# A change to a kernel

A Trainium2 kernel in raw Bass. Each change is traced through the code before it is run; then its result is given, and at the end why.

## The inputs

From the reference program:

~~~python
kernel_name = 'mk_conv_attn_hybrid_d2_conv_nchw256_r2_65a750'
~~~

The reference program's inputs, by name, type and shape:

~~~text
x: float32 [8, 128, 32, 32]
L0_conv_w1: float32 [128, 128, 3, 3]
L0_conv_b1: float32 [128]
L0_conv_w2: float32 [72, 128, 3, 3]
L0_conv_b2: float32 [72]
L0_conv_wd: float32 [128, 128, 3, 3]
L1_attn_Wq: float32 [1024, 128]
L1_attn_Wk: float32 [128, 128]
L1_attn_Wv: float32 [128, 128]
L1_attn_Wo: float32 [128, 1024]
L1_ffn_W_gat: float32 [128, 16]
L1_ffn_att_src: float32 [4, 4]
L1_ffn_att_dst: float32 [4, 4]
L1_ffn_b_gat: float32 [16]
L1_ffn_ln_gamma: float32 [16]
L1_ffn_ln_beta: float32 [16]
L1_ffn_W1: float32 [4, 128, 256]
L1_ffn_b1: float32 [4, 256]
L1_ffn_W2: float32 [4, 256, 128]
L1_ffn_b2: float32 [4, 128]
L1_ffn_edge_index: int32 [2, 524288]
~~~

## The kernel

This version passes the check below. Parts that the changes do not touch are left out, as marked.

~~~python
import concourse.bass as bass
from concourse import mybir
from contextlib import ExitStack
ds = bass.ds
f32 = mybir.dt.float32
bf16 = mybir.dt.bfloat16
i32 = mybir.dt.int32
u32 = mybir.dt.uint32
ALU = mybir.AluOpType
ACT = mybir.ActivationFunctionType
AX = mybir.AxisListType
P = 128
B, C, WID = 8, 128, 32
HW = WID * WID
NT = HW // P
DG, TAPS = 4, 9
CG = C // DG
NOFF = 2 * DG * TAPS
PITCH = WID + 2
PADN = 1280
BASE = 2 * PITCH + 2
CORNER = (0, 1, PITCH, PITCH + 1)
FRONT = 40
TROWS = PADN + FRONT
HEADS = 8
NODES = B * HW
HI = NODES // P
M = NODES
E = 524288
EXP, HF, PAY, RES = 4, 16, 20, 24
NPOS = 66 * 8192
PCOLS = NPOS // P
ROW = 64
ROWBITS = 6
NCH = NPOS // (P * ROW)
NGRP = NODES // 512
NEG = -1e30
E_UNIT, E_CH = 8, 32
E_NU = E_CH // E_UNIT
C_CH, C_GK = 27, 8
C_NCH = -(-E // P // C_CH)
C_GRP = C_NCH // C_GK
C_GC = C_CH * C_GK
C_COLS = C_NCH * C_CH
C_HALVES = C_NCH * E_UNIT // E_CH // 2
class Chain:
    def __init__(self,eng,sem,per=0): self.eng,self.sem,self.per,self.n,self.base=eng,sem,per,0,0
    def body(self,i): self.base=i*self.per; self.n=0
    def end(self): assert self.n==self.per,(self.n,self.per)
    def mark(self,ins): self.n+=1; return ins.then_inc(self.sem,1)
    def sync(self): self.eng.wait_ge(self.sem,self.base+self.n)
    def __call__(self,ins): self.mark(ins); self.sync()
def conv_phase(nc,A,table,x_all,idx_all,w4_all,wdT,ident,dbg=None):
    with ExitStack() as ctx:
        sb=lambda n,s,d: ctx.enter_context(nc.sbuf_tensor(n,s,d))
        pb=lambda n,s,d: ctx.enter_context(nc.psum_tensor(n,s,d))
        sem=lambda n: ctx.enter_context(nc.semaphore("c_"+n))
        w1n=sb("w1n",[P,C*TAPS],f32); w2n=sb("w2n",[NOFF,C*TAPS],f32); wdn=sb("wdn",[P,C*TAPS],f32)
        w1T=sb("w1T",[P,TAPS,P],f32); w2T=sb("w2T",[P,TAPS,NOFF],f32)
        b1=sb("b1c",[P,1],f32); b2=sb("b2c",[P,NOFF],f32)
        gavg=sb("gavg",[P,P],f32)
        bst=sb("bst",[P,B,2,6],f32); mv=sb("mv",[P,B,2],f32)
        mean=sb("mean",[P,B],f32); rstd=sb("rstd",[P,B],f32); dev=sb("dev",[P,B],f32)
        xpad=sb("xpad",[P,2,PADN],f32); hpad=sb("hpad",[P,2,PADN],f32)
        off=sb("off",[NOFF,2,512],f32)
        Fs=sb("Fs",[P,2,10,P],f32)
        pxi=sb("pxi",[P,NT],i32); pyx=sb("pyx",[P,NT,2],f32); yi=sb("yi",[P,NT],i32); xi=sb("xi",[P,NT],i32)
        kyx=sb("kyx",[P,DG*TAPS,2],f32); kyi=sb("kyi",[P,TAPS],i32); kxi=sb("kxi",[P,TAPS],i32)
        gbase=sb("gbase",[P,DG],i32); gbf=sb("gbf",[P,DG],f32)
        basec=sb("basec",[P,NT,NOFF],f32)
        pos=sb("posyx",[P,NT,NOFF],f32); fli=sb("fli",[P,NT,NOFF],i32); fl=sb("fl",[P,NT,NOFF],f32); gt=sb("gt",[P,NT,NOFF],f32)
        whi=sb("whi",[P,NT,NOFF],f32); wlo=sb("wlo",[P,NT,NOFF],f32)
        ixf=sb("ixf",[P,NT,DG*TAPS],f32)
        tp=[pb(f"tp{i}",[P,4,P],f32) for i in range(3)]
        st_ps=pb("st_ps",[P,B],f32)
        c1=[pb(f"c1_{i}",[P,512],f32) for i in range(2)]
        c2=[pb(f"c2_{i}",[P,4,NOFF],f32) for i in range(2)]
        s_const=sem("const"); s_x=sem("x"); s_w=sem("w"); s_b=sem("b"); s_wt=sem("wt"); s_wt_ev=sem("wt_ev")
        s_mean=sem("mean_in"); s_gm=sem("group_mean"); s_var=sem("var_in"); s_gv=sem("group_var"); s_sq=sem("sqrt")
        s_pad=sem("padded"); s_zero=sem("zeroed"); s_c1=sem("conv1_done"); s_h=sem("hidden_ready"); s_c2=sem("conv2_done")
        ztile=sb("ztile",[P,FRONT*DG],f32); s_edge=sem("table_edges")
        s_off=sem("offsets_out"); s_ot=sem("offsets_transposed")
        s_c2r=sem("conv2_read"); s_F=sem("pixels_transposed"); s_Fe=sem("pixels_ready"); s_T=[sem(f"table_written{i}") for i in range(2)]
        s_ch=sem("dve_chain"); s_lp=sem("dve_loop_chain"); s_xfree=sem("xpad_free"); s_base=sem("base_ready"); s_pc=sem("pool_chain")
        T5=table.rearrange("(b rg) (j c) -> b rg j c",b=B,j=4)
        block=ctx.enter_context(nc.Block())
        @block.sync
        def _(sp):
            for b in range(B):
                sp.dma_start(x_all[:,b,:],A['x'][b].rearrange("c h w -> c (h w)")).then_inc(s_x,16)
            sp.dma_start(w1n[:,:],A['L0_conv_w1'].rearrange("o c a b -> o (c a b)")).then_inc(s_w,16)
            sp.dma_start(w2n[:,:],A['L0_conv_w2'].rearrange("o c a b -> o (c a b)")).then_inc(s_w,16)
            sp.dma_start(wdn[:,:],A['L0_conv_wd'].rearrange("o c a b -> o (c a b)")).then_inc(s_w,16)
            sp.dma_start(b1[:,:],A['L0_conv_b1'].rearrange("(p a) -> p a",a=1)).then_inc(s_b,16)
            sp.dma_start(b2[:,:],A['L0_conv_b2'].rearrange("(a n) -> a n",a=1).to_broadcast([P,NOFF])).then_inc(s_b,16)
            sp.wait_ge(s_zero,1)
            for b in range(B):
                for r0 in (0,PADN):
                    sp.dma_start(table[(b*TROWS+r0)*DG:(b*TROWS+r0+FRONT)*DG,:].rearrange("r c -> (r c)").rearrange("(p n) -> p n",p=P),ztile[:,:]).then_inc(s_edge,16)
            sp.wait_ge(s_edge,16*2*B)
            with sp.Fori(0,B//2) as it:
                for q in range(2):
                    b=it*2+q
                    sp.wait_ge(s_Fe,3*b+6)
                    for j in range(4):
                        o=FRONT-CORNER[j]
                        sp.dma_start(T5[ds(b,1),o*DG:(o+PADN)*DG,j,:].rearrange("b (p rg) c -> (b p) rg c",p=P),
                                     Fs[:,q].rearrange("p r (g c) -> p (r g) c",g=DG)).then_inc(s_T[q],16)
            for q in range(2): sp.wait_ge(s_T[q],16*4*B//2)
        @block.gpsimd
        def _(pool):
            pc=Chain(pool,s_pc)
            pc.mark(nc.gpsimd.memset(ident[:,:],0.0)); pc.mark(nc.gpsimd.memset(gavg[:,:],0.25))
            pc(nc.gpsimd.iota(pxi[:,:],pattern=[[P,NT]],base=0,channel_multiplier=1))
            nc.gpsimd.iota(kyi[:,:],pattern=[[1,3],[0,3]],base=-1,channel_multiplier=0)
            nc.gpsimd.iota(kxi[:,:],pattern=[[0,3],[1,3]],base=-1,channel_multiplier=0)
            nc.gpsimd.iota(gbase[:,:],pattern=[[1,DG]],base=DG*(BASE+FRONT),channel_multiplier=0).then_inc(s_const,1)
            nc.gpsimd.affine_select(out=ident[:,:],in_=ident[:,:],compare_op=ALU.not_equal,fill=1.0,base=0,pattern=[[-1,P]],channel_multiplier=1)
            pc(nc.gpsimd.affine_select(out=gavg[:,:],in_=gavg[:,:],compare_op=ALU.is_ge,fill=0.0,base=0,pattern=[[-4,32],[0,4]],channel_multiplier=1))
            nc.gpsimd.affine_select(out=gavg[:,:],in_=gavg[:,:],compare_op=ALU.is_ge,fill=0.0,base=3,pattern=[[4,32],[0,4]],channel_multiplier=-1).then_inc(s_const,1)
        def trs():
            for t in range(TAPS): yield w1n[:,t::TAPS],w1T[:,t,:],P
            for t in range(TAPS): yield w2n[:,t::TAPS],w2T[:,t,:],NOFF
            for t in range(TAPS): yield wdn[:,t::TAPS],wdT[:,t,:],P
        @block.tensor
        def _(pe):
            pe.wait_ge(s_const,2); pe.wait_ge(s_w,48)
            for n,(src,dst,m) in enumerate(trs()):
                if n>=3: pe.wait_ge(s_wt_ev,n-2)
                nc.tensor.transpose(tp[n%3][:,0,0:m],src,ident[0:m,0:m]).then_inc(s_wt,1)
            pe.wait_ge(s_mean,1)
            nc.tensor.matmul(st_ps[:,:],gavg[:,:],mean[:,:],start=True,stop=True).then_inc(s_gm,1)
            pe.wait_ge(s_var,1)
            nc.tensor.matmul(st_ps[:,:],gavg[:,:],dev[:,:],start=True,stop=True).then_inc(s_gv,1)
            pe.wait_ge(s_wt_ev,27)
            pe.sem_inc(s_c1,4); pe.sem_inc(s_F,6); pe.sem_inc(s_c2,4); pe.sem_inc(s_ot,2)
            with pe.Fori(0,B//2) as it:
                for q in range(2):
                    b=it*2+q
                    pe.wait_ge(s_pad,b+1)
                    xv=xpad[:,q]
                    for r in range(3):
                        nt=min(4,10-4*r)
                        pe.wait_ge(s_Fe,3*b+r)
                        for k in range(nt):
                            last=nc.tensor.transpose(tp[r][:,k,:],xv[:,4*r+k::PADN//P],ident[:,:])
                        last.then_inc(s_F,1)
                    for h in range(2):
                        pe.wait_ge(s_off,b*2+h+1)
                        for t in range(TAPS):
                            o=BASE+(16*h+t//3-1)*PITCH+t%3-1
                            last=nc.tensor.matmul(c1[h][:,:],w1T[:,t,:],xv[:,o:o+16*PITCH].rearrange("p (r w) -> p r w",w=PITCH)[:,:,0:WID],start=(t==0),stop=(t==TAPS-1))
                        last.then_inc(s_c1,1)
                    hv=hpad[:,q]
                    pe.wait_ge(s_h,b*2+4)
                    for h in range(2):
                        pe.wait_ge(s_off,b*2+h+1)
                        for t in range(TAPS):
                            o=BASE+(16*h+t//3-1)*PITCH+t%3-1
                            last=nc.tensor.matmul(c1[h][0:NOFF,:],w2T[:,t,:],hv[:,o:o+16*PITCH].rearrange("p (r w) -> p r w",w=PITCH)[:,:,0:WID],start=(t==0),stop=(t==TAPS-1))
                        last.then_inc(s_c2,1)
                    for m in range(NT):
                        if m%4==0:
                            pe.wait_ge(s_off,b*2+m//4+3)
                            pe.wait_ge(s_c2r,b*2+m//4+1)
                        last=nc.tensor.transpose(c2[m//4][:,m%4,:],off[0:NOFF,m//4,(m%4)*P:(m%4+1)*P],ident[0:NOFF,0:NOFF])
                        if m%4==3: last.then_inc(s_ot,1)
        @block.scalar
        def _(act):
            for n,(src,dst,m) in enumerate(trs()):
                act.wait_ge(s_wt,n+1)
                nc.scalar.copy(dst,tp[n%3][:,0,0:m]).then_inc(s_wt_ev,1)
            act.wait_ge(s_var,2)
            nc.scalar.activation(rstd[:,:],rstd[:,:],ACT.Sqrt).then_inc(s_sq,1)
            act.sem_inc(s_Fe,3); act.sem_inc(s_h,2); act.sem_inc(s_off,2)
            act.wait_ge(s_b,32); act.wait_ge(s_zero,1)
            with act.Fori(0,B//2) as it:
                for q in range(2):
                    b=it*2+q
                    act.wait_ge(s_T[q],it*64)
                    for r in range(3):
                        nt=min(4,10-4*r)
                        act.wait_ge(s_F,b*3+r+7)
                        nc.scalar.activation(Fs[:,q,4*r:4*r+nt,:],tp[r][:,0:nt,:],ACT.Identity).then_inc(s_Fe,1)
                    for h in range(2):
                        act.wait_ge(s_c1,b*2+h+5)
                        act.wait_ge(s_c2,b*2+1)
                        o=BASE+16*h*PITCH
                        nc.scalar.activation(hpad[:,q,o:o+16*PITCH].rearrange("p (r w) -> p r w",w=PITCH)[:,:,0:WID],
                            c1[h][:,:].rearrange("p (r w) -> p r w",w=WID),ACT.Identity,bias=b1[:,0:1]).then_inc(s_h,1)
                    for h in range(2):
                        act.wait_ge(s_c2,b*2+h+5)
                        act.wait_ge(s_ot,b*2+h+1)
                        nc.scalar.activation(off[:,h,:],c1[h][0:NOFF,:],ACT.Identity).then_inc(s_off,1)
        @block.vector
        def _(dve):
            ch=Chain(dve,s_ch)
            nc.vector.memset(xpad[:,:,:],0.0)
            ch.mark(nc.vector.memset(ztile[:,:],0.0))
            ch(nc.vector.memset(hpad[:,:,:],0.0))
            dve.sem_inc(s_zero,1)
            ch.mark(nc.vector.memset(idx_all[:,B*NT*36:],0))
            dve.wait_ge(s_const,2)
            nc.vector.tensor_single_scalar(yi[:,:],pxi[:,:],5,op=ALU.logical_shift_right)
            ch(nc.vector.tensor_single_scalar(xi[:,:],pxi[:,:],31,op=ALU.bitwise_and))
            nc.vector.tensor_copy(pyx[:,:,0],yi[:,:])
            nc.vector.tensor_copy(pyx[:,:,1],xi[:,:])
            nc.vector.tensor_copy(gbf[:,:],gbase[:,:])
            kv=kyx[:,:,:].rearrange("p (g k) two -> p g k two",g=DG)
            nc.vector.tensor_copy(kv[:,:,:,0],kyi[:,:].unsqueeze(1).to_broadcast([P,DG,TAPS]))
            ch(nc.vector.tensor_copy(kv[:,:,:,1],kxi[:,:].unsqueeze(1).to_broadcast([P,DG,TAPS])))
            bv=basec[:,:,:].rearrange("p m (k two) -> p m k two",two=2)
            ch(nc.vector.tensor_tensor(bv,pyx[:,:,:].unsqueeze(2).to_broadcast([P,NT,DG*TAPS,2]),kyx[:,:,:].unsqueeze(1).to_broadcast([P,NT,DG*TAPS,2]),ALU.add))
            dve.wait_ge(s_b,32)
            ch(nc.vector.tensor_tensor(basec[:,:,:],basec[:,:,:],b2[:,:].unsqueeze(1).to_broadcast([P,NT,NOFF]),ALU.add))
            dve.wait_ge(s_x,16*B)
            for b in range(B):
                for h in range(2):
                    last=nc.vector.bn_stats(bst[:,b,h,:],x_all[:,b,h*512:(h+1)*512])
            ch(last)
            for b in range(B): last=nc.vector.bn_aggr(mv[:,b,:],bst[:,b,:,:])
            ch(last)
            nc.vector.tensor_copy(mean[:,:],mv[:,:,0]).then_inc(s_mean,1)
            dve.wait_ge(s_gm,1)
            dve.wait_ge(s_mean,1)
            ch(nc.vector.tensor_copy(mean[:,:],st_ps[:,:]))
            ch(nc.vector.tensor_sub(dev[:,:],mv[:,:,0],mean[:,:]))
            ch(nc.vector.tensor_mul(dev[:,:],dev[:,:],dev[:,:]))
            nc.vector.tensor_add(dev[:,:],dev[:,:],mv[:,:,1]).then_inc(s_var,1)
            dve.wait_ge(s_gv,1)
            nc.vector.tensor_scalar_add(rstd[:,:],st_ps[:,:],1e-5).then_inc(s_var,1)
            dve.wait_ge(s_sq,1)
            ch(nc.vector.reciprocal(rstd[:,:],rstd[:,:]))
            dve.sem_inc(s_c2r,2)
            lc=Chain(dve,s_lp,2*LK)
            with dve.Fori(0,B//2) as it:
                lc.body(it)
                for q in range(2):
                    b=it*2+q
                    def normalize(b,q):
                        nc.vector.tensor_scalar(xpad[:,q,BASE:BASE+WID*PITCH].rearrange("p (r w) -> p r w",w=PITCH)[:,:,0:WID],
                            x_all[:,ds(b,1),:].rearrange("p a (r w) -> p (a r) w",w=WID),mean[:,ds(b,1)],rstd[:,ds(b,1)],ALU.subtract,ALU.mult).then_inc(s_pad,1)
# ... lines 243 to 269 left out
LK=32
def compact_phase(nc,A,srclist,seg,res_d,car_d,comp,lim,ident):
    edges=A['L1_ffn_edge_index']
    with ExitStack() as ctx:
        sb=lambda n,s,d: ctx.enter_context(nc.sbuf_tensor(n,s,d))
        pb=lambda n,s,d: ctx.enter_context(nc.psum_tensor(n,s,d))
        sem=lambda n: ctx.enter_context(nc.semaphore("k_"+n))
# ... lines 277 to 281 left out
        V=sb("edge_values",[P,4,C_COLS],bf16)
        incl=sb("k_incl",[P,C_GC],f32); si=sb("k_si",[P,3,C_GC],i32); slot_lo=sb("slot_lo",[P,C_COLS],bf16); slot_hi=sb("slot_hi",[P,C_COLS],bf16)
        vtot=sb("kept",[P,C_NCH],f32); vm=sb("most_kept",[P,1],f32); vmi=sb("most_kept_i",[P,2],i32)
        OS=sb("slot_onehot",[P,2,C_CH,P],bf16); KH=sb("slot_tile",[P,2,C_CH,8],bf16); R=sb("spread",[P,2,C_CH,4,8],bf16)
        pt=pb("k_prefix",[P,2,C_GC],f32); cb=[pb(f"k_slots{i}",[P,4,8],f32) for i in range(2)]
# ... lines 287 to 292 left out
        def _(sp):
            sp.wait_ge(s_z,1)
            for row,t in ((1,dst),(0,src)):
                sp.dma_start(t[:,0:E//P],edges[row].rearrange("(p c) -> p c",p=P)).then_inc(s_ld,16)
            z=zeros[:,:].bitcast(f32)
            sp.dma_start(srclist.rearrange("(p j) one -> p (j one)",p=P),zeros[:,:]).then_inc(s_cl,16)
            sp.dma_start(car_d.rearrange("(p j) k -> p (j k)",p=P),z[:,0:NCH*2*PAY]).then_inc(s_cl,16)
            with sp.Fori(0,5) as k:
                sp.dma_start(seg.rearrange("(p j) c -> p (j c)",p=P)[:,ds(k*PCOLS,PCOLS)],z).then_inc(s_cl,16)
            with sp.Fori(0,RES) as k:
                sp.dma_start(res_d.rearrange("(p j) c -> p (j c)",p=P)[:,ds(k*PCOLS,PCOLS)],z).then_inc(s_cl,16)
            sp.wait_ge(s_cl,16*(7+RES))
        compv=comp[:,:,:,:].rearrange("p v u n -> p v (u n)")
        def n_iters(eng):
            eng.wait_ge(s_lim,1)
            return eng.value_load(lim[0:1,0:1],min_val=C_HALVES,max_val=4*C_HALVES)
        def slot_onehots(eng,it,k,c0,c1):
            return eng.tensor_tensor(OS[:,k%2,c0:c1],slot_lo[:,ds(it*C_GC+k*C_CH+c0,c1-c0)].unsqueeze(2).to_broadcast([P,c1-c0,P]),io_b[:,:].unsqueeze(1).to_broadcast([P,c1-c0,P]),ALU.is_equal)
        @block.gpsimd
        def _(pool):
# ... lines 313 to 316 left out
            iters=n_iters(pool)
            with pool.Fori(0,4) as u, pool.Fori(0,C_GRP) as it, pool.If(u*C_GRP+it<iters):
                for k in range(C_GK):
                    n=(u*C_GRP+it)*C_GK+k; q=k%2
                    pool.wait_ge(s_cm,n+1)
                    pool.wait_ge(s_kh,n+1)
                    nc.gpsimd.tensor_tensor(R[:,q],KH[:,q].unsqueeze(2).to_broadcast([P,C_CH,4,8]),
                        V[:,:,ds(it*C_GC+k*C_CH,C_CH)].rearrange("p v c -> p c v").unsqueeze(3).to_broadcast([P,C_CH,4,8]),ALU.mult).then_inc(s_rp,1)
        @block.tensor
        def _(pe):
            pe.wait_ge(s_b,1)
            pe.sem_inc(s_cm,2)
            with pe.Fori(0,C_GRP) as it:
                pe.wait_ge(s_valid,it+1)
                pe.wait_ge(s_sl,it+1)
                nc.tensor.matmul(pt[:,0,:],before_b[:,:],valid[:,:],start=True,stop=True)
                nc.tensor.matmul(pt[:,1,:],ones_b[:,:],valid[:,:],start=True,stop=True).then_inc(s_pt,1)
            iters=n_iters(pe)
            with pe.Fori(0,4) as u, pe.Fori(0,C_GRP) as it, pe.If(u*C_GRP+it<iters):
                for k in range(C_GK):
                    n=(u*C_GRP+it)*C_GK+k; q=k%2
                    pe.wait_ge(s_oh,n+1)
                    pe.wait_ge(s_rp,n+1)
                    pe.wait_ge(s_cv,n+1)
                    for j in range(C_CH):
                        last=nc.tensor.matmul(cb[q][:,:,:],OS[:,q,j,:],R[:,q,j],start=(j==0),stop=(j==C_CH-1))
                    last.then_inc(s_cm,1)
        @block.scalar
        def _(act):
            act.sem_inc(s_cv,2)
            iters=n_iters(act)
            with act.Fori(0,4) as u, act.Fori(0,C_GRP) as it, act.If(u*C_GRP+it<iters):
                for k in range(C_GK):
                    n=(u*C_GRP+it)*C_GK+k; q=k%2
                    act.wait_ge(s_cm,n+3)
                    nc.scalar.activation(compv[:,:,ds(n*8,8)],cb[q][:,:,:],ACT.Identity).then_inc(s_cv,1)
        @block.vector
        def _(dve):
# ... lines 355 to 357 left out
            ch.mark(nc.vector.memset(ones_b[:,:],1.0)); ch(nc.vector.memset(notfirst[:,:],1.0))
            ch(nc.vector.memset(notfirst[:,::C_CH],0.0))
            dve.wait_ge(s_cst,3)
            ch.mark(nc.vector.tensor_copy(before_b[:,:],before[:,:]))
# ... lines 362 to 365 left out
            gc=Chain(dve,s_g,C_GCH)
            with dve.Fori(0,C_GRP) as it:
                gc.body(it)
                d=dst[:,ds(it*C_GC,C_GC)]; s_=src[:,ds(it*C_GC,C_GC)]
# ... lines 370 to 381 left out
                gc(nc.vector.tensor_tensor_scan(out=incl[:,:],data0=notfirst[:,:],data1=pt[:,1,:],initial=0.0,op0=ALU.mult,op1=ALU.add))
                gc(nc.vector.tensor_copy(vtot[:,ds(it*C_GK,C_GK)],incl[:,C_CH-1::C_CH]))
                gc(nc.vector.tensor_tensor(incl[:,:],incl[:,:],pt[:,1,:],ALU.subtract))
                gc(nc.vector.tensor_tensor(si[:,0],incl[:,:],pt[:,0,:],ALU.add))
# ... lines 386 to 398 left out
            iters=n_iters(dve)
            with dve.Fori(0,4) as u, dve.Fori(0,C_GRP) as it, dve.If(u*C_GRP+it<iters):
                for k in range(C_GK):
                    n=(u*C_GRP+it)*C_GK+k; q=k%2
                    dve.wait_ge(s_cm,n+1)
                    nc.vector.tensor_tensor(KH[:,q],slot_hi[:,ds(it*C_GC+k*C_CH,C_CH)].unsqueeze(2).to_broadcast([P,C_CH,8]),io_b[:,ds(u*8,8)].unsqueeze(1).to_broadcast([P,C_CH,8]),ALU.is_equal).then_inc(s_kh,1)
                    slot_onehots(nc.vector,it,k,0,C_CH).then_inc(s_oh,1)
def rank_phase(nc,srclist,comp,lim,start_f,end_f,ident):
    ctx=ExitStack()
    with ctx:
        sb=lambda n,s,d: ctx.enter_context(nc.sbuf_tensor(n,s,d))
        pb=lambda n,s,d: ctx.enter_context(nc.psum_tensor(n,s,d))
        sem=lambda n: ctx.enter_context(nc.semaphore("r_"+n))
        iota_i=sb("iota_i",[P,P],i32); iota_b=sb("iota_b",[P,P],bf16); iota1_b=sb("iota1_b",[P,P],bf16)
        ident_b=sb("ident_b",[P,P],bf16); node=sb("node",[P,HI],i32); sti=sb("r_sti",[P,HI],u32)
        before=sb("before",[P,P],f32)
        dropped=sb("dropped",[P,E_CH],f32)
        OL=sb("OL",[P,2,E_UNIT,P],bf16); OH=sb("OH",[P,2,E_UNIT,HI],bf16)
        OLT=sb("OLT",[P,2,2,4,P],f32)
# ... lines 418 to 422 left out
        D=[pb(f"D{i}",[P,E_UNIT,HI],f32) for i in range(2)]
        OLT16=sb("OLT16",[P,2,2,4,P],bf16); notbefore=sb("notbefore",[P,P],bf16)
        T=[pb(f"T{i}",[P,4,P],bf16) for i in range(2)]
        G=[pb(f"G{i}",[P,4,P],f32) for i in range(2)]
        PP=[pb(f"PP{i}",[P,E_UNIT,HI],f32) for i in range(2)]
        S={n: sem(n) for n in (
# ... lines 429 to 432 left out
        def s(n): return S[n]
        compv=comp[:,:,:,:].rearrange("p v u n -> p v (u n)")
        def n_iters(eng): return eng.value_load(lim[0:1,0:1],min_val=C_HALVES,max_val=4*C_HALVES)
        def part_of(v,it,half,u=0,n=E_CH): return compv[:,v,ds((it*2+half)*E_CH+u*E_UNIT,n)]
# ... lines 437 to 448 left out
            def put(pos_ap,val_ap,done):
                nc.gpsimd.indirect_dma_start(out=srclist,out_offset=bass.IndirectOffsetOnAxis(ap=pos_ap,axis=0),in_=val_ap,in_offset=None,
                    bounds_check=NPOS-1,oob_is_err=False).then_inc(done,16)
# ... lines 452 to 533 left out
        def _(dve):
            ch=s("dve_chain"); k=[0]
            def link(ins):
                k[0]+=1; ins.then_inc(ch,1); dve.wait_ge(ch,k[0])
# ... lines 538 to 544 left out
            def onehots(it,half,u):
                q=u%2
                nc.vector.tensor_tensor(OL[:,q],part_of(0,it,half,u,E_UNIT).unsqueeze(2).to_broadcast([P,E_UNIT,P]),
                    iota1_b[:,:].unsqueeze(1).to_broadcast([P,E_UNIT,P]),ALU.is_equal)
                return nc.vector.tensor_tensor(OH[:,q],part_of(1,it,half,u,E_UNIT).unsqueeze(2).to_broadcast([P,E_UNIT,HI]),
                    iota_b[:,0:HI].unsqueeze(1).to_broadcast([P,E_UNIT,HI]),ALU.is_equal)
# ... lines 551 to 572 left out
            with dve.Fori(0,4*C_HALVES) as it, dve.If(it<iters):
                for half in range(2):
                    c=[0]
                    K=E_NU+1
                    def sl(ins):
                        c[0]+=1; ins.then_inc(s("m_chain"),1); dve.wait_ge(s("m_chain"),it*2*K+half*K+c[0])
                    def gen(u):
                        n=it*2*E_NU+half*E_NU+u
                        dve.wait_ge(s("p_done"),n+1)
                        onehots(it,half,u).then_inc(s("oh_ready"),1)
                    def snapshot(u):
                        n=it*2*E_NU+half*E_NU+u
                        dve.wait_ge(s("d_done"),n+1)
                        dve.wait_ge(s("p_done"),n+1)
                        dve.wait_ge(s("snap_ready"),n+1)
                        nc.vector.tensor_copy(snap[:,u%2,0],snap[:,1-u%2,E_UNIT])
                        nc.vector.tensor_tensor(snap[:,u%2,1:E_UNIT+1],D[u%2][:,:,:],snap[:,1-u%2,E_UNIT:E_UNIT+1,:].to_broadcast([P,E_UNIT,HI]),ALU.add).then_inc(s("snap_ready"),1)
                    def extract(u):
                        n=it*2*E_NU+half*E_NU+u
                        dve.wait_ge(s("p_done"),n+3)
                        dve.wait_ge(s("p_free"),n+2)
                        sl(nc.vector.tensor_tensor(prod[:,:,:],PP[u%2][:,:,:],OH[:,u%2],ALU.mult))
                        nc.vector.tensor_reduce(posf[:,E_UNIT*u:E_UNIT*(u+1)],prod[:,:,:],axis=AX.X,op=ALU.add).then_inc(s("p_free"),1)
# ... lines 596 to 609 left out
def mix_phase(nc,A,table,x_all,t_all,idx_all,w4_all,wdT,ident):
    with ExitStack() as ctx:
        sb=lambda n,s,d: ctx.enter_context(nc.sbuf_tensor(n,s,d))
        sem=lambda n: ctx.enter_context(nc.semaphore("m_"+n))
        bank=[ctx.enter_context(nc.psum_tensor(f"bank{i}",[P,4,P],f32)) for i in range(8)]
# ... lines 615 to 622 left out
        KT=sb("KT",[P,8,P],f32); V=sb("V",[P,8,P],f32); QT=sb("QT",[P,HW],f32)
# ... lines 624 to 640 left out
        def _(sp):
            for n,(src,_) in enumerate(parts):
                if n>=2: sp.wait_ge(s_wt,n-1)
                sp.dma_start(wbuf(n),src).then_inc(s_w[n%2],16)
        @block.gpsimd
        def _(pool):
            with pool.Fori(0,B*NT) as g:
                for k in range(3):
                    pool.wait_ge(s_stage[k],g+1)
                    pool.sem_inc(s_go,1)
                    for i in range(12):
                        nc.gpsimd.indirect_dma_start(out=patch[:,k,i//DG,i%DG,:],out_offset=None,in_=table,
                            in_offset=bass.IndirectOffsetOnAxis(ap=stage[:,k,i:i+1],axis=0)).then_inc(s_patch[k],16)
# ... lines 654 to 661 left out
            def sample(g,k):
                pe.wait_ge(s_wp,g*3+k+1)
                pe.wait_ge(s_ve,g*3+k)
                for t in range(3): last=nc.tensor.transpose(bank[6][:,t,:],wsum[:,k,t,:],ident[:,:])
                last.then_inc(s_v,1)
            def project(g,k):
                pe.wait_ge(s_ve,g*3+k+1)
                if k==0: pe.wait_ge(s_rl,g)
                for t in range(3):
                    last=nc.tensor.matmul(bank[7][:,0,:],vT[:,k,t,:],wdT[:,3*k+t,:],start=(k+t==0),stop=(k==2 and t==2))
                last.then_inc(s_pj,1)
                if k==2:
                    pe.wait_ge(s_xs,g+1)
                    pe.wait_ge(s_t,g)
                    nc.tensor.transpose(bank[7][:,1,:],xs[:,:],ident[:,:]).then_inc(s_conv,1)
            def queries(hh):
                pe.wait_ge(s_wqh,hh+1)
                pe.wait_ge(s_p,hh*NT+7)
                for i in range(2):
                    nc.tensor.matmul(bank[i][:,:,:],wqh[:,:],tnT[:,i*512:(i+1)*512],start=True,stop=True).then_inc(s_q,1)
            def scores(hh,i):
                if i==0: pe.wait_ge(s_qe,hh*2+2)
                elif i==1: pe.wait_ge(s_gs,hh*2)
                else: pe.wait_ge(s_p,hh*NT+i+7)
                for k in range(2):
                    last=nc.tensor.matmul(bank[2*(i%2)+k][:,:,:],QT[:,i*P:(i+1)*P],KT[:,4*k:4*k+4,:],start=True,stop=True)
                last.then_inc(s_s,1)
            def gather(hh,i):
                pe.wait_ge(s_p,hh*NT+i+9); pe.wait_ge(s_wo,hh*NT+i+1)
                for k in range(2):
                    last=nc.tensor.matmul(bank[4+k][:,:,:],wos[:,i%2,:],pr[:,i%2,k*512:(k+1)*512],start=(i==0),stop=(i==NT-1))
                last.then_inc(s_g,1)
# ... lines 694 to 737 left out
            def samples_out(g,k):
                act.wait_ge(s_v,g*3+k+4)
                act.wait_ge(s_pj,g*3+k+1)
                nc.scalar.activation(vT[:,k],bank[6][:,0:3,:],ACT.Identity).then_inc(s_ve,1)
            def relu(g):
                act.wait_ge(s_conv,g+1)
                act.wait_ge(s_t,g)
                nc.scalar.activation(rl[:,:],bank[7][:,0,:],ACT.Relu).then_inc(s_rl,1)
            def queries_out(hh):
                for i in range(2):
                    act.wait_ge(s_q,hh*2+i+1)
                    nc.scalar.activation(QT[:,i*512:(i+1)*512],flat(bank[i][:,:,:]),ACT.Identity).then_inc(s_qe,1)
# ... lines 750 to 797 left out
            def x_tile(b,m,g):
                dve.wait_ge(s_conv,g)
                nc.vector.tensor_copy(xs[:,:],x_all[:,ds(b,1),ds(m*P,P)].rearrange("p a n -> p (a n)")).then_inc(s_xs,1)
# ... lines 801 to 814 left out
            def add_conv(g):
                dve.wait_ge(s_rl,g+1)
                nc.vector.tensor_tensor(t_all[:,ds(g,1),:].rearrange("p a c -> p (a c)"),bank[7][:,1,:],rl[:,:],ALU.add).then_inc(s_t,1)
            def maximum(hh,i):
                q=i%2; hc.base=hh*HKM
                if i==0: hc.n=0
                dve.wait_ge(s_s,hh*NT+i+1)
                hc.mark(nc.vector.reduce_max(mx2[:,q,0:1],flat(bank[2*q][:,:,:]),AX.X))
                hc(nc.vector.reduce_max(mx2[:,q,1:2],flat(bank[2*q+1][:,:,:]),AX.X))
                hc(nc.vector.tensor_tensor(mx[:,q:q+1],mx2[:,q,0:1],mx2[:,q,1:2],ALU.max))
                nc.vector.tensor_scalar_mul(nmx[:,q:q+1],mx[:,q:q+1],-0.25).then_inc(s_m,1)
            def scale_wo(hh,i):
                q=i%2
                dve.wait_ge(s_p,hh*NT+i+9)
                hc(nc.vector.tensor_tensor(sm[:,q:q+1],sm2[:,q,0:1],sm2[:,q,1:2],ALU.add))
                hc(nc.vector.reciprocal(ri[:,q:q+1],sm[:,q:q+1]))
                nc.vector.tensor_scalar(wos[:,q,:],WoT[:,i,:],ri[:,q:q+1],None,ALU.mult).then_inc(s_wo,1)
# ... lines 832 to 869 left out
LKM=17; HKM=8*5
def gat_phase(nc,A,O,t_all,start_f,end_f,srclist,seg,pay_d,res_d,car_d,y_d,ident):
    with ExitStack() as ctx:
        sb=lambda n,s,d: ctx.enter_context(nc.sbuf_tensor(n,s,d))
        sem=lambda n: ctx.enter_context(nc.semaphore("g_"+n))
        bank=[ctx.enter_context(nc.psum_tensor(f"gb{i}",[P,4,P],f32)) for i in range(8)]
        W=sb("Wg",[P,HF],f32); att=sb("att",[P,2,HF],f32); cst=sb("lncst",[P,3,HF],f32)
# ... lines 877 to 894 left out
        def n_end(eng):
            eng.wait_ge(s_eni,1)
            return eng.value_load(eni[P-1:P,HI-1:HI],min_val=NODES-1,max_val=NPOS-1)
        def group(c):
            return nc.s_assert_within(c,0,NGRP-1,skip_runtime_bounds_check_because="it stands where the chunk is known to be under NGRP")
        def on(c,end): return c*(P*ROW)<=end
        with ExitStack() as loop:
            lb=lambda n,s,d: loop.enter_context(nc.sbuf_tensor(n,s,d))
# ... lines 903 to 1057 left out
                    def take_h(m):
                        g=b*NT+m
                        dve.wait_ge(s_h,g+3)
                        nc.vector.tensor_copy(h_all[:,ds(g,1),:].rearrange("p a k -> p (a k)"),bank[2+m%2][:,0,0:HF]).then_inc(s_he,1)
# ... lines 1062 to 1157 left out
        with ExitStack() as tail:
            lb=lambda n,s,d: tail.enter_context(nc.sbuf_tensor(n,s,d))
# ... lines 1160 to 1163 left out
            s_ch=tail.enter_context(nc.semaphore("g_tail_chain"))
            block=tail.enter_context(nc.Block())
            @block.sync
            def _(sp):
                with sp.Fori(0,NGRP//2) as it:
                    for q in range(2):
                        sp.wait_ge(s_yu,it*2+q+1)
                        sp.sem_inc(s_go,1)
                        sp.dma_start(ysb[:,q].rearrange("p m n -> p (m n)"),yv[ds(it*2+q,1),:,:].rearrange("a p n -> (a p) n")).then_inc(s_yl[q],16)
            @block.tensor
            def _(pe):
                with pe.Fori(0,NGRP//2) as it:
                    for q in range(2):
                        c=it*2+q
                        pe.wait_ge(s_acc,c+1)
                        pe.wait_ge(s_oe,c+1)
                        for m in range(4): last=nc.tensor.transpose(bank[q][:,m,:],acc4[:,q,m,:],ident[:,:])
                        last.then_inc(s_o,1)
# ... lines 1182 to 1273 left out
C_GCH=20
SCK=57
LKM=17; HKM=40
def program(nc, A, O):
    with ExitStack() as ctx:
        keep = lambda n, s, d: ctx.enter_context(nc.sbuf_tensor(n, s, d))
        dram = lambda n, s, d: nc.dram_tensor(n, s, d, kind="Internal").ap()
# ... lines 1281 to 1290 left out
        with ExitStack() as edges:
            comp = edges.enter_context(nc.sbuf_tensor("kept_edges", [P, 4, 4, C_NCH * E_UNIT], bf16))
            lim = edges.enter_context(nc.sbuf_tensor("iterations", [P, 1], i32))
# ... lines 1294 to 1296 left out
        with ExitStack() as images:
            hold = lambda n, s, d: images.enter_context(nc.sbuf_tensor(n, s, d))
# ... lines 1299 to 1305 left out
def kernel(**inputs):
    import numpy as np
    import concourse.bacc as bacc
    from concourse.bass_utils import run_bass_kernel_spmd
    nc = bacc.Bacc("TRN2", target_bir_lowering=False, num_devices=1)
    arrays = {name: np.ascontiguousarray(a) for name, a in inputs.items()}
    A = {name: nc.dram_tensor(name, a.shape, mybir.dt.from_np(a.dtype), kind="ExternalInput").ap()
         for name, a in arrays.items()}
    O = {"out": nc.dram_tensor("out", (B, C, WID, WID), f32, kind="ExternalOutput").ap()}
    program(nc, A, O)
    result = run_bass_kernel_spmd(nc, [arrays], core_ids=[0])
    return result.results[0]["out"]
~~~

## The check

Each version is built for the chip and then run in the instruction-level simulator with its race detector on. The run must end, and the outputs must be finite and agree with the reference within bounds. A version can fail by a data race, a semaphore race, a deadlock, NaN or inf, wrong values, a read of memory that it has not written, or a refusal by the build. The simulator fills memory that was never written with NaN and refuses most reads of bytes that still belong to an earlier tile.

## Change 1, to the kernel above

~~~diff
--- before.py
+++ after.py
@@ -37,7 +37,7 @@
 NEG = -1e30
 E_UNIT, E_CH = 8, 32
 E_NU = E_CH // E_UNIT
-C_CH, C_GK = 27, 8
+C_CH, C_GK = 29, 8
 C_NCH = -(-E // P // C_CH)
 C_GRP = C_NCH // C_GK
 C_GC = C_CH * C_GK
~~~

### Trace

1. The diff has one hunk: `C_CH, C_GK = 27, 8` becomes `29, 8`. Derived names that move are `C_NCH`, `C_GRP`, `C_GC`, `C_COLS` and `C_HALVES`. Affected buffers include `V`, `incl`, `si`, `slot_lo`, `slot_hi`, `vtot`, `OS`, `KH`, `R`, the PSUM tensor `pt`, `comp`, and the loop counts of compact_phase and rank_phase change too.

2. The constants by hand, with E//P = 4096. Before: C_NCH = ceil(4096/27) = 152, C_GRP = 152//8 = 19 exactly, C_GC = 216, C_COLS = 4104, C_HALVES = 1216//32//2 = 19. After: C_NCH = ceil(4096/29) = 142, since 29*141 = 4089. C_GRP = 142//8 = 17 with remainder 6, C_GC = 232, C_COLS = 4118, C_HALVES = 1136//32//2 = 35//2 = 17.

3. Does `pt` still fit one bank? `[P,2,C_GC]` f32 takes 2*232*4 = 1856 bytes, under the 2048 the Trainium skill's PSUM page gives for a bank. Each matmul writes 232 columns, and both have `start=True,stop=True`. The second clears bits, not the data of `pt[:,0,:]`. This closes. `cb[q]` stays at 32 columns.

4. Is there slot capacity? A chunk now holds at most 29*128 = 3712 edges. Slots are 4 values of u by 8 high values by 128 low values = 4096, so 3712 fits.

5. Space: `OS` grows by 2*2*128*2 = 1024 bytes per partition, `R` by 256, `KH` by 64, `si` by 192 and `incl` by 64. `V` grows 112. `comp` shrinks by 4*4*80*2 = 2560 bytes. Growth is small and the total cannot be formed.

6. Do the semaphores still balance? In the first compact loop all engines use C_GRP. In the second, n = (u*17+it)*8+k. First trip n = 0: PE waits `s_oh>=1`, `s_rp>=1`, `s_cv>=1`; `s_cv` starts at 2. At n = 1 the waits ask for 2. A middle trip, u = 1, it = 0, k = 0, gives n = 136, directly after 135. The last possible n is 543. ACT waits `s_cm>=n+3`, met by the initial 2 plus n+1 groups. Two-deep `q` reuse is held by `s_cm>=n+1`, since the matmul of n-2 is then done. No race or hang comes from the count itself.

7. Do compact_phase and rank_phase agree? Compact writes columns n*8 of `compv`, up to 544*8 = 4352. Rank reads `(it*2+half)*E_CH` for at most 4*17 = 68 trips of 64 columns, again 4352, inside 4*1136 = 4544. One group supplies 64 columns, one rank trip. Bounds close and no unwritten `comp` column is read here.

8. Which edges does the group loop cover? `d=dst[:,ds(it*C_GC,C_GC)]` runs it = 0..16. The first trip covers 0..231, the middle (it = 8) 1856..2087, the last 3712..3943. The load `t[:,0:E//P]` fills 0..4095. Columns 3944..4095 are 152 columns, or 152*128 = 19456 edges, that no printed loop touches. Before, 19*216 = 4104 covered all. Those edges never reach `comp`, so the attention sums would be wrong.

9. What about `vtot`? It is `[P,C_NCH]` = 142 columns. The only printed writer is `vtot[:,ds(it*C_GK,C_GK)]`, which ends at 16*8+7 = 135. Columns 136..141 have no printed writer; with the old constants the loop filled all 152. `vm` (`most_kept`, `[P,1]`) is evidently its reduction, leading through `vmi` to `lim`. The reducing line is in the omitted part of compact_phase and is not settled here. If it spans the declared width, it reads six never-written columns per partition. In `program`, the `edges` scope precedes `images`, so little has been written at those addresses.

10. Could the later stages hide this? `iters` comes from `lim` through `value_load(...,min_val=C_HALVES,max_val=4*C_HALVES)`, so a fault in the maximum would strike before any edge is summed. The dropped edges of step 8 would show only at the final comparison.

11. Weighing: 142 chunks do not divide by 8, so six chunks are lost on every schedule. Finite wrong values are certain from printed lines if nothing stops earlier. The reduction over the partly written `vtot` would be met first, in the first phase, as a read of memory nobody wrote. That is the forecast, with wrong values next.

Verdict before the run: it reads memory that it has not written, or goes out of bounds (chance of passing: 2 in 100).

### Result

The version read memory that it had not written, or went out of bounds.

~~~text
RuntimeError: Attempt to read data for sbuf tensor kept (id: 28) accessed memory that's partially uninitialized
~~~

## Trying a fix

Step 9 found it: `kept` is `vtot`, 142 columns wide, of which the group loop writes 136; the six left over are the partially uninitialized part. A repair must make `C_NCH` a multiple of `C_GK`, which also restores step 8's 152 edge columns.

~~~diff
--- before.py
+++ after.py
@@ -39,5 +39,5 @@
 E_NU = E_CH // E_UNIT
 C_CH, C_GK = 29, 8
-C_NCH = -(-E // P // C_CH)
+C_NCH = -(-E // P // (C_CH * C_GK)) * C_GK
 C_GRP = C_NCH // C_GK
 C_GC = C_CH * C_GK
~~~

`C_NCH` becomes 144, so 18 groups write all of `vtot` and cover 4176 columns, past 4096. `C_HALVES` is 18: 72 rank trips of 64 columns read 4608, exactly what `comp` holds. The padding grows from 8 to 80 columns; the left-out fill likely follows `C_COLS`, and a fixed width there would fail. `V` and the slot tensors gain 58 columns over the failing version, a small risk for space. Chance of passing: 86 in 100.

The patched version passed the check.

The run confirms that whole groups remove the refused read, and the outputs agree with the reference, so step 8's columns are handled. The patched version was not run on a chip. The patch cures the fault and keeps 29 columns per chunk; it gives up only a little space and takes 18 groups, one more than the failing version and one fewer than the kernel before the change. The try's word that a repair must make `C_NCH` a multiple of `C_GK` is too strict: a shorter last group, with the later loops fitted to it, could also cover the six chunks. The forecast's word on the left-out fill was a guess, marked as likely; the pass bears out the result, not how that fill is written.

## Why change 1 failed

The deciding rule comes from the code: `C_GRP = C_NCH // C_GK` drops a remainder, so every chunk must belong to a full group. Before the change, 27 made exactly 19 groups. The refusal of unwritten bytes comes from the message.

A chip would be harmed too (not run): 19456 edges stay outside the group loop, and the maximum would likely take in leftover bytes.

The trace in hindsight. The forecast before the run was right. Step 9 decided it, with the remainder found in step 2. The message settles step 9's doubt that some reader touches the unwritten part of `kept`; it does not show that the reader is the reduction into `vm`, which rests on left-out lines. The words "little has been written at those addresses" and the phase order behind step 11 also rest on unprinted parts of `program`. The second fault, the edges of step 8, stood behind the refusal, and its effect on the outputs was not reached; the patched version does not have it, since 18 groups of 232 columns cover the 4096 loaded.

To carry over. When a chunk size, a group size or an input length changes and a group count is taken from the chunk count by floor division, recompute the remainder: unless other code takes the leftover chunks, a nonzero one leaves the tail of the input unprocessed, and the tail of a per-chunk buffer unwritten where only the group loop fills it.
